# A change to a kernel

A Trainium2 kernel in raw Bass. Each change is traced through the code before it is run; then its result is given, and at the end why.

## The inputs

From the reference program:

~~~python
kernel_name = 'mk_gnn_preln_d2_gnn_r8_118a41'
~~~

The reference program's inputs, by name, type and shape:

~~~text
x: float32 [12500, 128]
src: int32 [200000]
dst: int32 [200000]
edge_attr_50: float32 [200000, 50]
L0_gnn_W_rel: float32 [128, 128]
L0_gnn_W_root: float32 [128, 128]
L0_gnn_b_rel: float32 [128]
L1_gnn_We1: float32 [50, 128]
L1_gnn_be1: float32 [128]
L1_gnn_We2: float32 [128, 128]
L1_gnn_be2: float32 [128]
L1_gnn_Wn1: float32 [128, 128]
L1_gnn_bn1: float32 [128]
L1_gnn_Wn2: float32 [128, 128]
L1_gnn_bn2: float32 [128]
~~~

## The kernel

This version passes the check below. Parts that the changes do not touch are left out, as marked.

~~~python
from contextlib import ExitStack
import concourse.bass as bass
from concourse import mybir
F32 = mybir.dt.float32
I32 = mybir.dt.int32
ALU = mybir.AluOpType
ACT = mybir.ActivationFunctionType
AX = mybir.AxisListType
P = 128
N_NODES = 12500
N_EDGES = 200000
D = 128
D_EDGE = 50
EPS = 1e-5
TB = 4
BLOCK = TB * P
N_BLOCKS = -(-N_EDGES // BLOCK)
U = 17
ITERS = N_BLOCKS // U
assert ITERS * U == N_BLOCKS
GROUPS = -(-N_NODES // BLOCK)
N_PAD = GROUPS * BLOCK
# ... lines 23 to 32 stand in the diff
H_SETS = 5
assert GROUPS % H_SETS == 0
H_BY_ACT = (3, 4)
LATE = GROUPS - (ITERS - 1)
LATE_STEPS = -(-GROUPS // LATE)
assert LATE > 0 and BASE_MAX > N_NODES and LATE * LATE_STEPS - GROUPS < LATE
def build(nc, x, src_cols, dst_cols, dst_blocks, ef_blocks, w_rel_t, w_root_t, b_rel, we1, be1, we2, be2,
          wn1, bn1, wn2, bn2, out):
    h_rows = nc.dram_tensor("h_rows", (N_PAD, D), F32, kind="Internal").ap()
    h1_rows = nc.dram_tensor("h1_rows", (N_PAD, D), F32, kind="Internal").ap()
    y_rows = nc.dram_tensor("y_rows", (N_PAD, D), F32, kind="Internal").ap()
    lo_dram = nc.dram_tensor("lo_dram", (P, BLOCKS_PAD // P), I32, kind="Internal").ap()
    hi_dram = nc.dram_tensor("hi_dram", (P, BLOCKS_PAD // P), I32, kind="Internal").ap()
    def node_group(rows, g):
        return rows.rearrange("(g t p) f -> g p t f", t=TB, p=P)[bass.ds(g, 1)].rearrange("g p t f -> p (g t) f")
    with ExitStack() as ctx:
        def sb(name, shape, dt=F32):
            return ctx.enter_context(nc.sbuf_tensor(name, shape, dt))
        def bank(name):
            return ctx.enter_context(nc.psum_tensor(name, [P, TB * P], F32))
        def sem(name):
            return ctx.enter_context(nc.semaphore(name))
        agg = [sb("agg0", [P, N_PAD]), sb("agg1", [P, N_PAD])]
        rows = sb("rows", [P, U, TB, D])
        onehot = sb("onehot", [P, 2, GB * TB, P])
        idx = sb("idx", [P, U * TB], I32)
# ... lines 59 to 66 stand in the diff
        lo_sb = sb("lo_sb", [P, BLOCKS_PAD // P], I32)
        hi_sb = sb("hi_sb", [P, BLOCKS_PAD // P], I32)
        base_all = sb("base_all", [P, BLOCKS_PAD], I32)
        hi_row = sb("hi_row", [1, BLOCKS_PAD], I32)
        sum_base = sb("sum_base", [P, N_SUMS], I32)
        sum_hi = sb("sum_hi", [1, N_SUMS], I32)
        base_row = sb("base_row", [1, N_SUMS], I32)
        diff_row = sb("diff_row", [1, N_SUMS], I32)
        due_row = sb("due_row", [1, N_SUMS], I32)
# ... lines 76 to 82 stand in the diff
        iota_i = sb("iota_i", [P, P], I32)
        part_i = sb("part_i", [P, 1], I32)
        iota_f = sb("iota_f", [P, P])
        part_f = sb("part_f", [P, 1])
        ident = sb("ident", [P, P])
        eps = sb("eps", [P, 1])
        w_rel_sb, w_root_sb = sb("w_rel_sb", [D, D]), sb("w_root_sb", [D, D])
        we1_sb, we2_sb = sb("we1_sb", [D_EDGE, D]), sb("we2_sb", [D, D])
        wn1_sb, wn2_sb = sb("wn1_sb", [D, D]), sb("wn2_sb", [D, D])
        be1_col, be2_col, bn1_col = sb("be1_col", [D, 1]), sb("be2_col", [D, 1]), sb("bn1_col", [D, 1])
        b_rel_all, bn2_all = sb("b_rel_all", [P, D]), sb("bn2_all", [P, D])
        e_stats, e_mv = sb("e_stats", [P, U, TB, 6]), sb("e_mv", [P, U, TB, 2])
        e_std, e_rstd, e_shift = sb("e_std", [P, U, TB]), sb("e_rstd", [P, U, TB]), sb("e_shift", [P, U, TB])
        n_stats, n_mv = sb("n_stats", [P, LATE, TB, 6]), sb("n_mv", [P, LATE, TB, 2])
        n_std, n_rstd = sb("n_std", [P, LATE, TB]), sb("n_rstd", [P, LATE, TB])
        n_shift = sb("n_shift", [P, LATE, TB])
        xs, ys = sb("xs", [P, LATE, TB, D]), sb("ys", [P, LATE, TB, D])
        def node_sets(name, k):
            return [sb(name, [P, TB, D])[:, :, :]] + [rows[:, (LATE - 1) * k + r, :, :] for r in range(LATE - 1)]
        def flat(sets):
            return [s.rearrange("p t f -> p (t f)") for s in sets]
        node_work = sb("node_work", [P, 3, BLOCK])
        def work_sets(k):
            return [node_work[:, k, :].rearrange("p (t f) -> p t f", t=TB),
                    *(rows[:, (LATE - 1) * k + r, :, :] for r in range(LATE - 1))]
        hs, h1s = work_sets(0)[0], work_sets(1)
# ... lines 109 to 125 stand in the diff
        h_x = [xs[:, 0, :, :], xs[:, 1, :, :], xs[:, 2, :, :], hs, h1s[0]]
        h_out = [ys[:, 0, :, :], ys[:, 1, :, :], ys[:, 2, :, :],
                 *(s.rearrange("p (t f) -> p t f", t=TB) for s in (hT[0], aggT[0]))]
        h_turn = [*hid_ps, *ew_ps]
        assert LATE <= 3
        s_idx_a, s_idx_b = sem("s_idx_a"), sem("s_idx_b")
        s_dst, s_blk, s_lo_out, s_hi_out = sem("s_dst"), sem("s_blk"), sem("s_lo_out"), sem("s_hi_out")
        s_lohi, s_lohi_back = sem("s_lohi"), sem("s_lohi_back")
        s_wts = sem("s_wts")
        s_iota, s_const, s_setup, s_plan = sem("s_iota"), sem("s_const"), sem("s_setup"), sem("s_plan")
        s_ident, s_pass = sem("s_ident"), sem("s_pass")
        s_rows = [[sem(f"s_rows{l}_{g}") for g in range(G)] for l in range(2)]
# ... lines 138 to 144 stand in the diff
        s_hid, s_silu, s_ew, s_msg = sem("s_hid_done"), sem("s_silu"), sem("s_ew_done"), sem("s_msg")
        s_ew_t, s_weights = sem("s_ew_turned"), sem("s_weights")
        s_nx, s_nT, s_nbias = sem("s_nx"), sem("s_nT"), sem("s_nbias")
        s_nx1 = sem("s_nx1")
        s_nbn, s_nstats, s_nstd, s_nrecip = sem("s_nbn"), sem("s_nstats"), sem("s_nstd"), sem("s_nrecip")
        s_nshift = sem("s_nshift")
        s_no, s_nh1, s_ny, s_h1_out, s_y_out = sem("s_no"), sem("s_nh1"), sem("s_ny"), sem("s_h1_out"), sem("s_y_out")
        s_my, s_mhid, s_msilu, s_mo, s_mbias = sem("s_my"), sem("s_mhid"), sem("s_msilu"), sem("s_mo"), sem("s_mbias")
        s_mout, s_out = sem("s_mout"), sem("s_out")
        s_hx = [sem(f"s_hx{r}") for r in range(H_SETS)]
        s_hbn, s_hstats, s_hstd, s_hrecip = sem("s_hbn"), sem("s_hstats"), sem("s_hstd"), sem("s_hrecip")
        s_hshift, s_hh, s_hturn = sem("s_hshift"), sem("s_hh"), sem("s_hturn")
        s_hcopy = [sem(f"s_hcopy{r}") for r in range(H_SETS)]
        s_hstore = [sem(f"s_hstore{r}") for r in range(H_SETS)]
        block = ctx.enter_context(nc.Block())
        N_WTS = 11
        def blocks_of(g):
            return range(g * GB, min((g + 1) * GB, U))
        def landed(i, g):
            share = 16 * TB * len(blocks_of(g))
# ... lines 165 to 172 stand in the diff
        def load_plan(eng):
            eng.wait_ge(s_plan, 1)
            most = -(-N_PAD // P) + 1
            passes0 = eng.value_load(plan[0:1, 0:1], min_val=1, max_val=most * -(-MAX_RUNS // R))
            n_late = eng.value_load(plan[0:1, 1:2], min_val=1, max_val=LATE_STEPS)
            passes1 = eng.value_load(plan[0:1, 2:3], min_val=1, max_val=most)
            return passes0, passes1, n_late
        def loop_group(it):
            return (it + (GROUPS - 1)) % GROUPS
        def late_groups(j):
            return [(j * LATE + (GROUPS - LATE + r)) % GROUPS for r in range(LATE)]
        def side_by_side(updates):
            for u in sorted(updates[0]):
                for steps in updates:
                    steps[u]()
        def updates(layer, passes, n_late):
            return passes * (ITERS - 1 + layer) + n_late * LATE
        @block.sync
        def _(sp):
            def load_idx(it, first, last, s):
                sp.dma_start(idx[:, first * TB:last * TB],
                             src_cols[:, bass.ds(it * (U * TB) + first * TB, (last - first) * TB)]).then_inc(s, 16)
# ... lines 195 to 200 left out
            def store_h(k, r):
                hold(sp, s_hh, k * H_SETS + (r + 1))
# ... lines 203 to 208 left out
            for dst, b in ((b_rel_all, b_rel), (bn2_all, bn2)):
                sp.dma_start(dst[:, :], b.to_broadcast([P, D])).then_inc(s_wts, 16)
# ... lines 211 to 215 left out
            sp.dma_start(base_all[:, :], lo_row.to_broadcast([P, BLOCKS_PAD])).then_inc(s_lohi_back, 16)
# ... lines 217 to 225 left out
            for r in range(H_SETS):
                hold(sp, s_hstore[r], 16 * (GROUPS // H_SETS + 1))
            hold(sp, s_hturn, GROUPS)
            passes0, passes1, n_late = load_plan(sp)
            def node_x(groups, n):
                hold(sp, s_ny, n + 1)
                for r, g in enumerate(groups):
                    sp.dma_start(xs[:, r, :, :], node_group(x, g)).then_inc(s_nx, 16)
            def next_idx(layer, i, it):
                for g in range(HALF // GB):
                    hold(sp, s_rows[layer][g], landed(i, g))
                load_idx(it + 1, 0, HALF, s_idx_a)
                for g in range(HALF // GB, G):
                    hold(sp, s_rows[layer][g], landed(i, g))
# ... lines 240 to 247 left out
            hold(sp, s_y_out, updates(0, passes0, n_late) * 16)
            def node_y(groups, n):
                hold(sp, s_mout, n + 1)
# ... lines 251 to 258 left out
                node_y(late_groups(j), passes1 * ITERS + j * LATE)
        @block.gpsimd
        def _(pool):
            nc.gpsimd.iota(iota_i[:, :], pattern=[[1, P]], base=0, channel_multiplier=0)
            nc.gpsimd.iota(part_i[:, :], pattern=[[0, 1]], base=0, channel_multiplier=1)
            nc.gpsimd.iota(due_row[:, :], pattern=[[BLOCK, ITERS], [0, G]], base=0,
                           channel_multiplier=0).then_inc(s_iota, 1)
            passes_so_far = pool.alloc_register("passes_so_far")
            pool.reg_mov(passes_so_far, 1)
            def gather(layer, table, i, loads):
                for g in range(G):
                    if g == 0:
                        hold(pool, s_idx_a, loads * 16 + 16)
# ... lines 272 to 278 stand in the diff
                        for t in range(TB):
                            j = u * TB + t
                            pool.indirect_dma_start(
                                out=rows[:, u, t, :], out_offset=None, in_=table,
                                in_offset=bass.IndirectOffsetOnAxis(ap=idx[:, j:j + 1], axis=0),
                            ).then_inc(s_rows[layer][g], 16)
            with pool.Fori(0, passes_so_far) as p:
                gather(0, x, p * ITERS, p * ITERS)
                for r in range(H_SETS):
                    hold(pool, s_hstore[r], 16 * (GROUPS // H_SETS + 1))
                with pool.Fori(1, ITERS) as it:
                    i = p * ITERS + it
                    gather(0, h_rows, i, i)
                hold(pool, s_plan, 1)
                pool.reg_load(passes_so_far, plan[0:1, 0:1])
            passes0, passes1, n_late = load_plan(pool)
            hold(pool, s_h1_out, updates(0, passes0, n_late) * 16)
            hold(pool, s_ny, updates(0, passes0, n_late) + 1)
# ... lines 297 to 301 left out
        def _(pe):
            pe.sem_inc(s_seg[1], G)
            pe.sem_inc(s_weights, 1)
            for r in range(H_SETS):
                pe.sem_inc(s_hstore[r], 16)
                pe.sem_inc(s_hcopy[r], 1)
            pe.wait_ge(s_ident, 1)
            pe.wait_ge(s_run, 1)
            pe.matmul(node[:, 0:P], scratch[:, 0:P], ident[:, :], start=True, stop=True).then_inc(s_run_max, 1)
            with pe.Fori(0, GROUPS // H_SETS) as k:
                for r in range(H_SETS):
                    n = k * H_SETS + r
                    pe.wait_ge(s_hcopy[r], k + 1)
                    pe.wait_ge(s_hh, n + 1)
                    for t in range(TB):
                        tr = pe.transpose(h_turn[r][:, t * P:(t + 1) * P], h_out[r][:, t, :], ident[:, :])
                    tr.then_inc(s_hturn, 1)
            for r in range(H_SETS):
                hold(pe, s_hcopy[r], GROUPS // H_SETS + 1)
# ... lines 321 to 329 stand in the diff
                g, k = u // GB, u % GB
                if k == 0:
# ... lines 332 to 338 stand in the diff
            def node_update0(n, r):
                def product():
                    pe.wait_ge(s_nT, n + 1)
                    for t in range(TB):
                        o = node_o[r][:, t * D:(t + 1) * D]
# ... lines 344 to 350 stand in the diff
                with pe.Fori(1, ITERS) as it:
                    i = p * ITERS + it
                    steps = node_update0(p * (ITERS - 1) + it - 1, 0)
                    for g in range(G):
                        if g in steps:
                            steps[g]()
                        run_sums(i, g)
            hold(pe, s_acc[0], passes0 * N_SUMS + 1)
            with pe.Fori(0, n_late) as j:
                side_by_side([node_update0(passes0 * (ITERS - 1) + j * LATE + r, r) for r in range(LATE)])
            def edge_hidden(i, u, freed):
                g, k = u // GB, u % GB
                if freed is not None:
                    hold(pe, s_weights, freed + 1)
# ... lines 365 to 368 left out
            def edge_weights(i, u):
                pe.wait_ge(s_silu, i * U + (u + 1))
                pe.matmul(hid_ps[u % 3][:, :], we2_sb[:, :], hidden[:, u % 2, :], start=True, stop=True
                          ).then_inc(s_ew_t, 1)
            def edge_turned(i, u):
                pe.wait_ge(s_weights, i * U + (u + 2))
                for t in range(TB):
                    tr = pe.transpose(ew_ps[u % 2][:, t * P:(t + 1) * P], weights[:, u % 2, t * P:(t + 1) * P],
                                      ident[:, :])
                tr.then_inc(s_ew, 1)
            def node_update1(g, n, r, acc_done):
                def hidden_layer():
                    hold(pe, s_mout, n - r + 1)
                    hold(pe, s_acc[1], acc_done)
                    pe.matmul(node_t[r][:, :], wn1_sb[:, :], agg[1][:, bass.ds(g * BLOCK, BLOCK)],
                              start=True, stop=True).then_inc(s_mhid, 1)
                def product():
                    pe.wait_ge(s_msilu, n + 1)
                    for t in range(TB):
                        mm = pe.matmul(node_o[r][:, t * D:(t + 1) * D], hT[r][:, t * P:(t + 1) * P], wn2_sb[:, :],
                                       start=True, stop=True)
                    mm.then_inc(s_mo, 1)
                return {4: hidden_layer, 7: product}
# ... lines 392 to 419 left out
            hold(pe, s_weights, passes1 * ITERS * U + 2)
            hold(pe, s_silu, passes1 * ITERS * U + 2)
            with pe.Fori(0, n_late) as j:
                side_by_side([node_update1(g, passes1 * ITERS + j * LATE + r, r, passes1 * N_SUMS + 1)
                              for r, g in enumerate(late_groups(j))])
        @block.scalar
        def _(act):
            act.wait_ge(s_const, 1)
            with act.Fori(0, GROUPS // H_SETS) as k:
# ... lines 429 to 445 left out
                for r in H_BY_ACT:
                    act.wait_ge(s_hturn, k * H_SETS + (r + 1))
                    nc.scalar.activation(h_table[:, bass.ds(k * (H_SETS * BLOCK) + r * BLOCK, BLOCK)],
# ... lines 449 to 451 left out
            for r in range(H_SETS):
                hold(act, s_hcopy[r], GROUPS // H_SETS + 1)
            for r in range(H_SETS):
                hold(act, s_hstore[r], 16 * (GROUPS // H_SETS + 1))
# ... lines 456 to 458 left out
            def edge_relu(n, u):
                act.wait_ge(s_shift, n + (u + 1))
                for t in range(TB):
                    op = nc.scalar.activation(rows[:, u, t, :], rows[:, u, t, :], ACT.Relu,
# ... lines 463 to 473 left out
            def node_update0(g, n, r, acc_done, issued):
                def turned():
                    nc.scalar.activation(hT[r], h_table[:, bass.ds(g * BLOCK, BLOCK)], ACT.Copy)
                    act.wait_ge(s_acc[0], acc_done)
                    nc.scalar.activation(aggT[r], agg[0][:, bass.ds(g * BLOCK, BLOCK)],
# ... lines 479 to 499 left out
            hold(act, s_acc[0], passes0 * N_SUMS + 1)
            with act.Fori(0, n_late) as j:
                n = passes0 * (ITERS - 1) + j * LATE
                side_by_side([node_update0(g, n + r, r, passes0 * N_SUMS + 1, n + LATE)
# ... lines 504 to 514 left out
            def load_ef(it, g):
                first, blocks = g * GB, len(blocks_of(g))
                act.dma_start(ef[g % 2][:, 0:blocks, :],
                              ef_blocks[bass.ds(it * U + first, blocks)].rearrange("k c e -> c k e")
                              ).then_inc(s_ef[g % 2], 16)
            def edge_silu(i, u):
                act.wait_ge(s_hid, i * U + (u + 1))
                nc.scalar.activation(hidden[:, u % 2, :], hid_ps[u % 3][:, :], ACT.Silu,
# ... lines 523 to 530 left out
            with act.Fori(0, passes1) as p:
                with act.Fori(0, ITERS) as it:
                    i = p * ITERS + it
                    steps = node_update1(loop_group(it), i, 0, i + 1)
                    for u in range(U):
                        g = u // GB
                        if u == blocks_of(g)[-1]:
# ... lines 538 to 540 left out
                        else:
                            edge_silu(i + 1, 0)
                        edge_weights(i, u)
                        if u in steps:
                            steps[u]()
            edge_silu(passes1 * ITERS, 1)
            edge_weights(passes1 * ITERS, 0)
            hold(act, s_ew, passes1 * ITERS * U)
            for b in range(2):
                hold(act, s_ef[b], passes1 * (8 * G * ITERS) + 16)
            with act.Fori(0, n_late) as j:
                n = passes1 * ITERS + j * LATE
                side_by_side([node_update1(g, n + r, r, n + LATE) for r, g in enumerate(late_groups(j))])
# ... lines 554 to 560 stand in the diff
            dve.sem_inc(s_mout, 1)
            v.memset(eps[:, :], EPS).then_inc(s_const, 1)
            dve.wait_ge(s_iota, 1)
            v.tensor_copy(iota_ps, iota_i[:, :])
            v.tensor_copy(iota_f[:, :], iota_i[:, :])
            v.tensor_copy(part_f[:, :], part_i[:, :]).then_inc(s_setup, 1)
            dve.wait_ge(s_setup, 1)
            v.tensor_scalar(ident[:, :], iota_f[:, :], part_f[:, 0:1], None, ALU.is_equal).then_inc(s_ident, 1)
            dve.wait_ge(s_blk, 16)
            v.tensor_reduce(lo_sb[:, :], blk_sb[:, :, :], AX.X, ALU.min).then_inc(s_lohi, 1)
            v.tensor_reduce(hi_sb[:, :], blk_sb[:, :, :], AX.X, ALU.max).then_inc(s_lohi, 1)
            def stats_of(src, u, s_part, part, s_all):
                for t in range(TB):
                    op = v.bn_stats(e_stats[:, u, t, :], src[:, t, :])
                op.then_inc(s_part, 1)
                hold(dve, s_part, part)
# ... lines 577 to 579 left out
            def shift_of(u, s_root, s_inverse, s_done, count):
                dve.wait_ge(s_root, count)
                v.reciprocal(e_rstd[:, u, :], e_std[:, u, :]).then_inc(s_inverse, 1)
                dve.wait_ge(s_inverse, count)
                v.scalar_tensor_tensor(e_shift[:, u, :], e_mv[:, u, :, 0], -1.0, e_rstd[:, u, :],
                                       ALU.mult, ALU.mult).then_inc(s_done, 1)
            dve.wait_ge(s_dst, 16)
            dst_flat = dst_sb[:, :, :].rearrange("p k t -> p (k t)")
            by_group = run_of.rearrange("p (i e) -> p i e", e=U * TB)[:, :, bass.ds(0, G, step=GB * TB)]
            keep_start = scratch.rearrange("p (i e) -> p i e", e=U * TB)[:, :, bass.ds(0, G, step=GB * TB)]
            v.tensor_scalar(dst_flat, dst_flat, 1.0, None, ALU.add)
# ... lines 591 to 598 left out
            v.tensor_tensor_scan(run_of, scratch, run_of, 0.0, ALU.mult, ALU.add).then_inc(s_setup, 1)
            dve.wait_ge(s_setup, 5)
            v.tensor_reduce(run_last[:, :], run_of, AX.X, ALU.max).then_inc(s_setup, 1)
            dve.wait_ge(s_setup, 6)
            v.tensor_copy(scratch[:, 0:P], run_last[:, :].to_broadcast([P, P])).then_inc(s_run, 1)
            v.memset(agg[0][:, :], 0.0)
            dve.wait_ge(s_lohi_back, 32)
            def reduce_sums(dst, per_block, op):
                by_iter = per_block[:, 0:N_BLOCKS].rearrange("p (i u) -> p i u", u=U)
                out = dst[:, :].rearrange("p (i g) -> p i g", g=G)
                full = (G - 1) * GB
                v.tensor_reduce(out[:, :, 0:G - 1], by_iter[:, :, 0:full].rearrange("p i (g k) -> p i g k", k=GB),
                                AX.X, op)
                return v.tensor_reduce(out[:, :, G - 1], by_iter[:, :, full:U], AX.X, op)
            def run_targets(n):
# ... lines 614 to 620 stand in the diff
                    v.tensor_reduce(out[:, :, 0:G - 1], per_run[:, :, 0:full].rearrange(
# ... lines 622 to 632 stand in the diff
            reduce_sums(sum_hi, hi_row, ALU.max)
            v.memset(base_off[:, :], 0.0)
            v.memset(run_first[:, :], 0.0)
            v.tensor_copy(run_now, iota_f[:, 0:R]).then_inc(s_setup, 1)
            dve.wait_ge(s_setup, 8)
            v.tensor_scalar(sum_base1[:, :], sum_base[:, :], 1.0, None, ALU.add)
            v.tensor_copy(base_row[:, :], sum_base[0:1, :])
            v.tensor_tensor(diff_row[:, :], sum_hi[:, :], sum_base[0:1, :], ALU.subtract).then_inc(s_setup, 1)
            dve.wait_ge(s_setup, 9)
            v.tensor_reduce(span[:, 0:1], diff_row[:, :], AX.X, ALU.max).then_inc(s_setup, 1)
            dve.wait_ge(s_setup, 10)
            v.tensor_tensor(diff_row[:, :], sum_base[0:1, :], due_row[:, :], ALU.subtract).then_inc(s_setup, 1)
            v.tensor_scalar(plan[:, 2:3], span[:, 0:1], 7, None, ALU.arith_shift_right).then_inc(s_setup, 1)
            dve.wait_ge(s_setup, 12)
            v.tensor_reduce(span[:, 1:2], diff_row[:, :], AX.X, ALU.min).then_inc(s_setup, 1)
            dve.wait_ge(s_setup, 13)
            v.tensor_scalar(plan[:, 2:3], plan[:, 2:3], 1.0, None, ALU.add)
            v.tensor_scalar(span[:, 1:2], span[:, 1:2], 0.0, 1.0 - LATE_STEPS, ALU.is_ge, ALU.mult).then_inc(s_setup, 1)
            dve.wait_ge(s_setup, 14)
            v.tensor_scalar(plan[:, 1:2], span[:, 1:2], float(LATE_STEPS), None, ALU.add)
            dve.wait_ge(s_run_max, 1)
            v.tensor_reduce(run_last[:, :], node[:, 0:P], AX.X, ALU.max).then_inc(s_setup, 1)
            dve.wait_ge(s_setup, 15)
            v.tensor_scalar(run_turns[:, :], iota_f[0:1, 0:-(-MAX_RUNS // R)], float(R), run_last[0:1, 0:1],
                            ALU.mult, ALU.is_le).then_inc(s_setup, 1)
            dve.wait_ge(s_setup, 16)
            v.tensor_reduce(run_wrap[0:1, :], run_turns[:, :], AX.X, ALU.add).then_inc(s_setup, 1)
            dve.wait_ge(s_setup, 17)
            v.tensor_tensor(plan[:, 0:1], plan[:, 2:3], run_wrap[0:1, :], ALU.mult).then_inc(s_plan, 1)
            run_targets(0)
            with dve.Fori(0, GROUPS // H_SETS) as k:
# ... lines 664 to 666 left out
                def copy_h(r):
                    dve.wait_ge(s_hturn, k * H_SETS + (r + 1))
                    v.tensor_copy(h_table[:, bass.ds(k * (H_SETS * BLOCK) + r * BLOCK, BLOCK)],
# ... lines 670 to 678 left out
            def window_targets():
                full = (G - 1) * GB * TB
                dst = dst_sb[:, :, :].rearrange("p (i u) t -> p i (u t)", u=U)
                rel = dst_rel[:, 0:N_BLOCKS, :].rearrange("p (i u) t -> p i (u t)", u=U)
                base = sum_base1[:, :].rearrange("p (i g) -> p i g", g=G)
                v.tensor_tensor(rel[:, :, 0:full].rearrange("p i (g e) -> p i g e", g=G - 1),
                                dst[:, :, 0:full].rearrange("p i (g e) -> p i g e", g=G - 1),
                                base[:, :, 0:G - 1].unsqueeze(3).to_broadcast([P, ITERS, G - 1, GB * TB]),
                                ALU.subtract)
                return v.tensor_tensor(rel[:, :, full:U * TB], dst[:, :, full:U * TB],
                                       base[:, :, G - 1:G].to_broadcast([P, ITERS, U * TB - full]), ALU.subtract)
            def next_turn(n):
                v.tensor_scalar(run_first[:, :], run_first[:, :], float(R), None, ALU.add).then_inc(s_pass, 1)
# ... lines 692 to 694 left out
                v.tensor_scalar(base_step[:, :], run_wrap[:, :], float(P), None, ALU.mult)
                v.tensor_scalar(run_wrap[:, :], run_wrap[:, :], -1.0, 1.0, ALU.mult, ALU.add).then_inc(s_pass, 1)
                dve.wait_ge(s_pass, n + 3)
                v.tensor_tensor(run_first[:, :], run_first[:, :], run_wrap[:, :], ALU.mult)
                v.tensor_tensor(base_off[:, :], base_off[:, :], base_step[:, :], ALU.add)
                v.tensor_scalar(base_row[:, :], base_row[:, :], base_step[0:1, 0:1], float(BASE_MAX), ALU.add,
                                ALU.min).then_inc(s_pass, 1)
                dve.wait_ge(s_pass, n + 4)
                v.tensor_scalar(run_now, iota_f[:, 0:R], run_first[:, 0:1], None, ALU.add).then_inc(s_pass, 1)
                dve.wait_ge(s_pass, n + 5)
                run_targets(n + 5)
            def next_pass(n):
                v.tensor_scalar(dst_rel[:, :, :], dst_rel[:, :, :], float(P), None, ALU.subtract)
                v.tensor_scalar(base_row[:, :], base_row[:, :], float(P), float(BASE_MAX), ALU.add,
                                ALU.min).then_inc(s_pass, 1)
                dve.wait_ge(s_pass, n)
            def one_hot(it, g):
                tiles = len(blocks_of(g)) * TB
                return v.tensor_tensor(
                    onehot[:, g % 2, 0:tiles, :],
                    iota_ps.unsqueeze(1).to_broadcast([P, tiles, P]),
# ... lines 716 to 751 stand in the diff
                stats_of(rows[:, u, :, :], u, s_bn, p * U + (u + 1), s_stats)
            def edge_shift(p, u):
                shift_of(u, s_std, s_recip, s_shift, p * U + (u + 1))
            def node_stats(n, r):
                for t in range(TB):
                    op = v.bn_stats(n_stats[:, r, t, :], xs[:, r, t, :])
                op.then_inc(s_nbn, 1)
                hold(dve, s_nbn, n + 1)
                for t in range(TB):
                    op = v.bn_aggr(n_mv[:, r, t, :], n_stats[:, r, t, :])
                op.then_inc(s_nstats, 1)
            def node_shift(n, r):
                dve.wait_ge(s_nstd, n + 1)
                v.reciprocal(n_rstd[:, r, :], n_std[:, r, :]).then_inc(s_nrecip, 1)
                dve.wait_ge(s_nrecip, n + 1)
                v.scalar_tensor_tensor(n_shift[:, r, :], n_mv[:, r, :, 0], -1.0, n_rstd[:, r, :],
                                       ALU.mult, ALU.mult).then_inc(s_nshift, 1)
            def node_update0(n, r, loaded):
                def x1():
                    dve.wait_ge(s_no, n + 1)
                    o = node_o[r][:, :].rearrange("p (t f) -> p t f", t=TB)
                    v.tensor_tensor(o, o, b_rel_all[:, :].unsqueeze(1).to_broadcast([P, TB, D]),
                                    ALU.add).then_inc(s_nbias, 1)
                    dve.wait_ge(s_nbias, n + 1)
                    dve.wait_ge(s_nx, loaded * 16)
                    v.tensor_tensor(xs[:, r, :, :], o, xs[:, r, :, :], ALU.add).then_inc(s_nx1, 1)
                    dve.wait_ge(s_nx1, n + 1)
                    node_stats(n, r)
                def y():
                    dve.wait_ge(s_nh1, n + 1)
# ... lines 782 to 791 stand in the diff
                for u in range(U):
                    g = u // GB
                    if u + 2 < U:
                        edge_stats(p, u + 2)
                    if u + 1 < U:
# ... lines 797 to 819 stand in the diff
                n = passes0 * (ITERS - 1) + j * LATE
                side_by_side([node_update0(n + r, r, n + LATE) for r in range(LATE)])
            hold(dve, s_nT, updates(0, passes0, n_late))
            v.memset(agg[1][:, :], 0.0)
            window_targets()
            v.tensor_copy(base_row[:, :], sum_base[0:1, :]).then_inc(s_setup, 1)
            dve.wait_ge(s_setup, 18)
            def message(i, u):
                dve.wait_ge(s_ew, i * U + (u + 1))
                if u % GB == 0:
                    dve.wait_ge(s_rows[1][u // GB], landed(i, u // GB))
                ew = ew_ps[u % 2][:, :].rearrange("p (t f) -> p t f", t=TB)
                v.tensor_tensor(rows[:, u, :, :], ew, rows[:, u, :, :], ALU.mult).then_inc(s_msg, 1)
            def node_update1(n, r, loaded):
                def result():
                    dve.wait_ge(s_mo, n + 1)
                    o = node_o[r][:, :].rearrange("p (t f) -> p t f", t=TB)
                    v.tensor_tensor(o, o, bn2_all[:, :].unsqueeze(1).to_broadcast([P, TB, D]),
                                    ALU.add).then_inc(s_mbias, 1)
                    dve.wait_ge(s_mbias, n + 1)
                    dve.wait_ge(s_my, loaded * 16)
                    v.tensor_tensor(xs[:, r, :, :], o, ys[:, r, :, :], ALU.add).then_inc(s_mout, 1)
                return {10: result}
            def edge_blocks(i, it, first):
                steps = node_update1(i, 0, i + 1)
                for u in range(U):
                    g, k = u // GB, u % GB
# ... lines 847 to 855 stand in the diff
                        steps[u]()
            with dve.Fori(0, passes1) as p:
                one_hot(0, 0)
# ... lines 859 to 865 stand in the diff
                n = passes1 * ITERS + j * LATE
                side_by_side([node_update1(n + r, r, n + LATE) for r in range(LATE)])
def kernel(x, src, dst, edge_attr_50, L0_gnn_W_rel, L0_gnn_W_root, L0_gnn_b_rel, L1_gnn_We1, L1_gnn_be1,
           L1_gnn_We2, L1_gnn_be2, L1_gnn_Wn1, L1_gnn_bn1, L1_gnn_Wn2, L1_gnn_bn2):
    import numpy as np
    import concourse.bacc as bacc
    from concourse.bass_utils import run_bass_kernel_spmd as run
    edges_pad = N_BLOCKS * BLOCK
    x_pad = np.zeros((N_PAD, D), np.float32)
    x_pad[:N_NODES] = x
    src_pad = np.zeros(edges_pad, np.int32)
    src_pad[:N_EDGES] = src
    dst_pad = np.full(BLOCKS_PAD * BLOCK, N_NODES, np.int32)
# ... lines 879 to 882 left out
    for first in range(0, N_BLOCKS, U):
        for g in range(0, U, GB):
            tiles = min(GB, U - g) * TB
            order.append((first + g) * BLOCK + np.arange(P * tiles).reshape(P, tiles).T.ravel())
# ... lines 887 to 889 left out
    arrays = {
# ... lines 891 to 894 left out
        "ef_blocks": np.concatenate([ef_cols, ef_cols[:2 * GB]]),
# ... lines 896 to 910 left out
~~~

## The check

Each version is built for the chip and then run in the instruction-level simulator with its race detector on. The run must end, and the outputs must be finite and agree with the reference within bounds. A version can fail by a data race, a semaphore race, a deadlock, NaN or inf, wrong values, a read of memory that it has not written, or a refusal by the build. The simulator fills memory that was never written with NaN and refuses most reads of bytes that still belong to an earlier tile.

## Change 1, to the kernel above

~~~diff
--- before.py
+++ after.py
@@ -23,10 +23,12 @@
 BLOCKS_PAD = 512
 BASE_MAX = N_PAD - P
 HALF = 9
+HALF_G = 3
 GB = 3
 R = 3
 MAX_RUNS = GB * TB
-RUN_STEPS = 2 * R
+LAG = 2
+SUM_BUFS = 3
 G = -(-U // GB)
 N_SUMS = ITERS * G
 assert G % 2 == 0 and HALF % GB == 0 and U == (G - 1) * GB + 2
@@ -59,8 +61,8 @@
         dst_sb = sb("dst_sb", [P, N_BLOCKS, TB], I32)
         dst_rel = sb("dst_rel", [P, N_BLOCKS + GB, TB])
         run_slots = onehot[:, :, :, :].rearrange("p a b c -> p (a b) c")
-        run_hot = [run_slots[:, R * k:R * k + R, :] for k in range(2)]
-        run_sum = [run_slots[:, R * (2 + k):R * (2 + k) + R, :] for k in range(2)]
+        run_hot = [run_slots[:, R * g:R * g + R, :] for g in range(G)]
+        run_hots = [run_slots[:, R * HALF_G * b:R * HALF_G * (b + 1), :] for b in range(2)]
         scratch = run_slots.rearrange("p s c -> p (s c)")[:, 0:N_BLOCKS * TB]
         run_of = dst_rel[:, 0:N_BLOCKS, :].rearrange("p k t -> p (k t)")
         blk_sb = agg[1][:, 0:BLOCKS_PAD // P * BLOCK].bitcast(I32).rearrange("p (c e) -> p c e", e=BLOCK)
@@ -76,7 +78,7 @@
         span = sb("span", [1, 2], I32)
         plan = sb("plan", [1, 3], I32)
         sum_base1 = sb("sum_base1", [P, N_SUMS], I32)
-        run_dst = sb("run_dst", [P, N_SUMS, R])
+        run_dst = sb("run_dst", [P, N_SUMS + HALF_G, R])
         run_first, run_last, run_wrap = sb("run_first", [P, 1]), sb("run_last", [P, 1]), sb("run_wrap", [P, 1])
         base_off, base_step = sb("base_off", [P, 1]), sb("base_step", [P, 1])
         run_turns = sb("run_turns", [1, 4])
@@ -109,17 +111,21 @@
         hT, aggT = flat(node_sets("hT", 3)), flat(work_sets(2))
         ef = [sb("ef_a", [D_EDGE, GB, BLOCK])[:, :, :], node_work[0:D_EDGE, :, :]]
         hidden = sb("hidden", [P, 2, BLOCK])
+        run_sum = [run_slots[:, R * G:R * G + R, :], run_slots[:, R * (G + 1):R * (G + 1) + R, :],
+                   hidden[:, 0, 0:R * P].rearrange("p (r f) -> p r f", f=P)]
+        assert R * (G + 2) == 2 * GB * TB and G == 2 * HALF_G and LAG < SUM_BUFS
         consts_ps = bank("consts_ps")
         iota_ps = consts_ps[:, 0:P]
         run_now = consts_ps[:, P:P + R]
-        run_mask = consts_ps[:, 2 * P:2 * P + R * GB * TB].rearrange("p (r e) -> p r e", r=R)
+        run_mask = consts_ps[:, 2 * P:2 * P + R * U * TB].rearrange("p (r e) -> p r e", r=R)
         seg_ps = bank("seg")
         wide = ctx.enter_context(nc.psum_tensor("wide", [P, GB * BLOCK], F32))
         picked = wide[:, :].rearrange("p (e f) -> p e f", f=D)
         hid_ps = [wide[:, k * BLOCK:(k + 1) * BLOCK] for k in range(3)]
         ew_ps = [bank("ew_a"), bank("ew_b")]
         node = bank("node")
-        seg = [[seg_ps, ew_ps[0]], [seg_ps, seg_ps]]
+        run_seg = [seg_ps, ew_ps[0], ew_ps[1]]
+        assert G % len(run_seg) == 0
         node_t, node_o = [node, hid_ps[0], ew_ps[0]], [node, hid_ps[1], ew_ps[1]]
         weights = agg[0][:, 0:2 * BLOCK].rearrange("p (b e) -> p b e", e=BLOCK)
         h_table = agg[1]
@@ -138,7 +144,8 @@
         s_seg = [sem("s_seg_done0"), sem("s_seg_done1")]
         s_acc = [sem("s_acc_done0"), sem("s_acc_done1")]
         s_run, s_run_max = sem("s_run"), sem("s_run_max")
-        s_mask, s_sum = sem("s_mask"), sem("s_sum")
+        s_mask = sem("s_mask")
+        s_pick, s_sum = [sem(f"s_pick{r}") for r in range(R)], [sem(f"s_sum{r}") for r in range(R)]
         s_bn, s_recip = sem("s_bn"), sem("s_recip")
         s_stats, s_std, s_shift, s_h = sem("s_stats"), sem("s_std"), sem("s_shift"), sem("s_h")
         s_ef = [sem("s_ef_a"), sem("s_ef_b")]
@@ -165,8 +172,6 @@
             return i * share + share
         def summed(i, g):
             return i * G + (G + g + 1)
-        def runs_summed(i, g):
-            return (i * G + (G + g + 1)) * RUN_STEPS + 1
         def hold(eng, s, value):
             eng.wait_ge(s, value)
             eng.nop(nofuse=True)
@@ -272,7 +277,7 @@
                     if g == HALF // GB:
                         hold(pool, s_idx_b, loads * 16 + 16)
                     if layer == 0:
-                        hold(pool, s_sum, runs_summed(i, g) - RUN_STEPS * G)
+                        hold(pool, s_pick[R - 1], i * G + (g + 1))
                     else:
                         hold(pool, s_seg[1], i * G + (g + 1))
                     for u in blocks_of(g):
@@ -321,9 +326,9 @@
             passes0, passes1, n_late = load_plan(pe)
             pe.wait_ge(s_wts, 16 * N_WTS)
             def run_sums(i, g):
-                pe.wait_ge(s_sum, runs_summed(i, g))
+                pe.wait_ge(s_sum[R - 1], i * G + (G + g + 2))
                 for r in range(R):
-                    mm = pe.matmul(seg[0][g % 2][:, 0:P], run_sum[g % 2][:, r, :], run_hot[g % 2][:, r, :],
+                    mm = pe.matmul(run_seg[g % 3][:, 0:P], run_sum[g % SUM_BUFS][:, r, :], run_hot[g][:, r, :],
                                    start=(r == 0), stop=(r == R - 1))
                 mm.then_inc(s_seg[0], 1)
             def segment_sum(i, u):
@@ -332,7 +337,7 @@
                     pe.wait_ge(s_acc[1], i * G + (g + 1))
                 last = u == blocks_of(g)[-1]
                 for t in range(TB):
-                    mm = pe.matmul(seg[1][g % 2][:, 0:P], rows[:, u, t, :], onehot[:, g % 2, k * TB + t, :],
+                    mm = pe.matmul(seg_ps[:, 0:P], rows[:, u, t, :], onehot[:, g % 2, k * TB + t, :],
                                    start=(k == 0 and t == 0), stop=(last and t == TB - 1))
                 if last:
                     mm.then_inc(s_seg[1], 1)
@@ -344,7 +349,7 @@
                         pe.matmul(o, hT[r][:, t * P:(t + 1) * P], w_root_sb[:, :], start=True, stop=False)
                         mm = pe.matmul(o, aggT[r][:, t * P:(t + 1) * P], w_rel_sb[:, :], start=False, stop=True)
                     mm.then_inc(s_no, 1)
-                return {1: product}
+                return {2: product}
             with pe.Fori(0, passes0) as p:
                 for g in range(G):
                     run_sums(p * ITERS, g)
@@ -554,7 +559,12 @@
         @block.vector
         def _(dve):
             v = nc.vector
-            dve.sem_inc(s_sum, RUN_STEPS * G + 1)
+            for r in range(R):
+                dve.sem_inc(s_pick[r], G)
+                dve.sem_inc(s_sum[r], G + (r == R - 1))
+            dve.sem_inc(s_seg[0], G + LAG)
+            done = dve.alloc_register("sums_done")
+            dve.reg_mov(done, G)
             dve.sem_inc(s_acc[0], 1)
             dve.sem_inc(s_acc[1], 1)
             dve.sem_inc(s_ny, 1)
@@ -614,7 +624,7 @@
                 per_run = scratch.rearrange("p (i e) -> p i e", e=U * TB)
                 full = (G - 1) * GB * TB
                 for r in range(R):
-                    out = run_dst[:, :, r].rearrange("p (i g) -> p i g", g=G)
+                    out = run_dst[:, 0:N_SUMS, r].rearrange("p (i g) -> p i g", g=G)
                     v.scalar_tensor_tensor(scratch, run_of, run_now[:, r:r + 1], dst_flat,
                                            ALU.is_equal, ALU.mult).then_inc(s_pass, 1)
                     dve.wait_ge(s_pass, n + (2 * r + 1))
@@ -622,11 +632,11 @@
                         "p i (g e) -> p i g e", g=G - 1), AX.X, ALU.max)
                     v.tensor_reduce(out[:, :, G - 1], per_run[:, :, full:U * TB], AX.X, ALU.max).then_inc(s_pass, 1)
                     dve.wait_ge(s_pass, n + (2 * r + 2))
-                v.tensor_tensor(run_dst[:, :, :], run_dst[:, :, :],
+                v.tensor_tensor(run_dst[:, 0:N_SUMS, :], run_dst[:, 0:N_SUMS, :],
                                 sum_base1[:, :].unsqueeze(2).to_broadcast([P, N_SUMS, R]),
                                 ALU.subtract).then_inc(s_pass, 1)
                 dve.wait_ge(s_pass, n + (2 * R + 1))
-                v.tensor_scalar(run_dst[:, :, :], run_dst[:, :, :], base_off[:, 0:1], None,
+                v.tensor_scalar(run_dst[:, 0:N_SUMS, :], run_dst[:, 0:N_SUMS, :], base_off[:, 0:1], None,
                                 ALU.subtract).then_inc(s_pass, 1)
                 dve.wait_ge(s_pass, n + (2 * R + 2))
             reduce_sums(sum_base, base_all, ALU.min).then_inc(s_setup, 1)
@@ -716,36 +726,47 @@
                     dst_rel[:, bass.ds(it * U + g * GB, tiles // TB), :].rearrange("p k t -> p (k t)").unsqueeze(2)
                     .to_broadcast([P, tiles, P]),
                     ALU.is_equal)
-            def run_sums(i, it, g):
+            def masks(it):
+                v.tensor_tensor(run_mask,
+                                dst_rel[:, bass.ds(it * U, U), :].rearrange("p k t -> p (k t)")
+                                .unsqueeze(1).to_broadcast([P, R, U * TB]),
+                                run_now.unsqueeze(2).to_broadcast([P, R, U * TB]),
+                                ALU.is_equal).then_inc(s_mask, 1)
+            def one_hots(it, b):
+                slots = R * HALF_G
+                v.tensor_tensor(run_hots[b], iota_ps.unsqueeze(1).to_broadcast([P, slots, P]),
+                                run_dst[:, bass.ds(it * G + b * HALF_G, HALF_G), :].rearrange("p g r -> p (g r)")
+                                .unsqueeze(2).to_broadcast([P, slots, P]), ALU.is_equal)
+            def run_sums(g):
+                dve.reg_add(done, done, 1)
                 tiles = len(blocks_of(g)) * TB
                 first = g * GB
-                done = runs_summed(i, g) - RUN_STEPS
-                dve.wait_ge(s_sum, done)
-                v.tensor_tensor(run_mask[:, :, 0:tiles],
-                                dst_rel[:, bass.ds(it * U + first, tiles // TB), :].rearrange("p k t -> p (k t)")
-                                .unsqueeze(1).to_broadcast([P, R, tiles]),
-                                run_now.unsqueeze(2).to_broadcast([P, R, tiles]),
-                                ALU.is_equal).then_inc(s_mask, 1)
-                v.tensor_tensor(run_hot[g % 2], iota_ps.unsqueeze(1).to_broadcast([P, R, P]),
-                                run_dst[:, bass.ds(it * G + g, 1), :].rearrange("p g r -> p (g r)").unsqueeze(2)
-                                .to_broadcast([P, R, P]), ALU.is_equal)
-                dve.wait_ge(s_mask, i * G + (g + 1))
                 for r in range(R):
-                    if r > 0:
-                        dve.wait_ge(s_sum, done + 2 * r)
+                    dve.wait_ge(s_sum[(r + R - 1) % R], done)
                     v.tensor_tensor(picked[:, 0:tiles, :],
                                     rows[:, first:first + tiles // TB, :, :].rearrange("p k t f -> p (k t) f"),
-                                    run_mask[:, r, 0:tiles].unsqueeze(2).to_broadcast([P, tiles, P]),
-                                    ALU.mult).then_inc(s_sum, 1)
-                    dve.wait_ge(s_sum, done + (2 * r + 1))
-                    v.tensor_reduce(run_sum[g % 2][:, r, :], picked[:, 0:tiles, :].rearrange("p e f -> p f e"),
-                                         AX.X, ALU.add).then_inc(s_sum, 1)
-            def add_window(layer, i, it, g):
-                base = dve.value_load(base_row[0:1, bass.ds(it * G + g, 1)], min_val=0, max_val=BASE_MAX)
-                window = agg[layer][:, bass.ds(base, P)]
-                dve.wait_ge(s_acc[layer], i * G + (g + 1))
-                dve.wait_ge(s_seg[layer], i * G + (g + 1) if layer == 0 else summed(i, g))
-                v.tensor_tensor(window, seg[layer][g % 2][:, 0:P], window, ALU.add).then_inc(s_acc[layer], 1)
+                                    run_mask[:, r, first * TB:first * TB + tiles].unsqueeze(2)
+                                    .to_broadcast([P, tiles, P]),
+                                    ALU.mult).then_inc(s_pick[r], 1)
+                    dve.wait_ge(s_pick[r], done)
+                    v.tensor_reduce(run_sum[g % SUM_BUFS][:, r, :], picked[:, 0:tiles, :].rearrange("p e f -> p f e"),
+                                    AX.X, ALU.add).then_inc(s_sum[r], 1)
+            def add_runs(g, base, value):
+                window = agg[0][:, bass.ds(base, P)]
+                dve.wait_ge(s_seg[0], value)
+                v.tensor_tensor(window, run_seg[g % 3][:, 0:P], window, ALU.add).then_inc(s_acc[0], 1)
+            def window_bases(first, count):
+                return nc.values_load_multi_w_load_instructions(
+                    base_row[0:1, bass.ds(first, count)], engines=(mybir.EngineType.DVE,), min_val=0, max_val=BASE_MAX,
+                    skip_runtime_bounds_check_because="base_row holds node numbers clamped to BASE_MAX")[1]
+            def window_base(it, g):
+                return window_bases(it * G + g, 1)[0]
+            def add_window(i, it, g):
+                base = window_base(it, g)
+                window = agg[1][:, bass.ds(base, P)]
+                dve.wait_ge(s_acc[1], i * G + (g + 1))
+                dve.wait_ge(s_seg[1], summed(i, g))
+                v.tensor_tensor(window, seg_ps[:, 0:P], window, ALU.add).then_inc(s_acc[1], 1)
             def edge_stats(p, u):
                 if u % GB == 0:
                     dve.wait_ge(s_rows[0][u // GB], landed(p * ITERS, u // GB))
@@ -782,10 +803,14 @@
                     v.tensor_tensor(ys[:, r, :, :], xs[:, r, :, :], h1s[r], ALU.add).then_inc(s_ny, 1)
                 return {3: x1, 4: lambda: node_shift(n, r), 5: y}
             v.memset(dst_rel[:, N_BLOCKS:N_BLOCKS + GB, :], 0.0)
+            v.memset(run_dst[:, N_SUMS:N_SUMS + HALF_G, :], 0.0)
             hold(dve, s_hh, GROUPS)
             for r in range(H_SETS):
                 hold(dve, s_hcopy[r], GROUPS // H_SETS + 1)
             with dve.Fori(0, passes0) as p:
+                masks(0)
+                one_hots(0, 0)
+                one_hots(0, 1)
                 edge_stats(p, 0)
                 edge_stats(p, 1)
                 edge_shift(p, 0)
@@ -797,23 +822,36 @@
                         edge_shift(p, u + 1)
                     if u == blocks_of(g)[-1]:
                         dve.wait_ge(s_h, p * U + (u + 1))
-                        run_sums(p * ITERS, 0, g)
-                        if g > 0:
-                            add_window(0, p * ITERS, 0, g - 1)
+                        if g == 0:
+                            hold(dve, s_mask, p * ITERS + 1)
+                        run_sums(g)
+                        if g >= LAG:
+                            add_runs(g - LAG, window_base(0, g - LAG), done)
+                    if u == blocks_of(HALF_G + 1)[-1]:
+                        one_hots(1, 0)
                 with dve.Fori(1, ITERS) as it:
                     i = p * ITERS + it
                     n = p * (ITERS - 1) + it - 1
+                    masks(it)
+                    window_at = window_bases(it * G - LAG, G)
+                    landed_full = dve.snap(landed(i, 0))
+                    landed_last = dve.snap(landed(i, G - 1))
                     steps = node_update0(n, 0, n + 1)
                     for g in range(G):
-                        dve.wait_ge(s_rows[0][g], landed(i, g))
-                        run_sums(i, it, g)
-                        if g > 0:
-                            add_window(0, i, it, g - 1)
-                        else:
-                            add_window(0, i - 1, it - 1, G - 1)
+                        if g == 0:
+                            hold(dve, s_mask, i + 1)
+                        dve.wait_ge(s_rows[0][g], landed_full if g < G - 1 else landed_last)
+                        run_sums(g)
+                        add_runs((g + G - LAG) % G, window_at[g], done)
+                        if g == LAG - 1:
+                            one_hots(it, 1)
+                        if g == HALF_G + 1:
+                            one_hots(it + 1, 0)
                         if g in steps:
                             steps[g]()
-                add_window(0, p * ITERS + (ITERS - 1), ITERS - 1, G - 1)
+                for g in range(G - LAG, G):
+                    hold(dve, s_acc[0], (p + 1) * N_SUMS - G + (g + 1))
+                    add_runs(g, window_base(ITERS - 1, g), (p + 1) * N_SUMS + (g + LAG + 1))
                 dve.wait_ge(s_acc[0], p * N_SUMS + (N_SUMS + 1))
                 next_turn(p * (2 * R + 7) + (2 * R + 2))
             with dve.Fori(0, n_late) as j:
@@ -847,9 +885,9 @@
                     message(i, u)
                     if k == 0:
                         if g > 0:
-                            add_window(1, i, it, g - 1)
+                            add_window(i, it, g - 1)
                         elif not first:
-                            add_window(1, i - 1, it - 1, G - 1)
+                            add_window(i - 1, it - 1, G - 1)
                     if k == 1:
                         one_hot(it + (g + 1) // G, (g + 1) % G)
                     if u in steps:
@@ -859,7 +897,7 @@
                 edge_blocks(p * ITERS, 0, True)
                 with dve.Fori(1, ITERS) as it:
                     edge_blocks(p * ITERS + it, it, False)
-                add_window(1, p * ITERS + (ITERS - 1), ITERS - 1, G - 1)
+                add_window(p * ITERS + (ITERS - 1), ITERS - 1, G - 1)
                 dve.wait_ge(s_acc[1], p * N_SUMS + (N_SUMS + 1))
                 next_pass(passes0 * (2 * R + 7) + (2 * R + 2) + p + 1)
             with dve.Fori(0, n_late) as j:
~~~

### Trace

1. Hunks in order.
- Constants: `HALF_G = 3`, `LAG = 2`, `SUM_BUFS = 3`; `RUN_STEPS` goes.
- `run_hot` has one set per g, `run_hots` two halves; `run_dst` gains 3 entries.
- `run_sum` has three buffers, one in `hidden`; `run_mask` covers an iteration; `run_seg` spans three banks.
- `s_sum` splits into `s_pick[r]` and `s_sum[r]`; `runs_summed` goes.
- Pool waits on `s_pick[2]`; PE waits on `s_sum[2]`; layer 1 uses `seg_ps`; the product moves from step 1 to 2.
- DVE gets new seeds, register `done`, sliced `run_targets`, `masks`, `one_hots`, a new `run_sums`, `add_runs` and batched base loads.
- The two layer 0 loops, the tail and the `add_window` calls change.

2. Sizes. N_BLOCKS = 391 = 23*17, so ITERS = 23, G = 6, N_SUMS = 138. `onehot` has 24 slots: hot sets take 0..17, `run_sum` takes 18..20 and 21..23. The third sum uses 384 of 512 elements of `hidden[:, 0]`. The asserts give 3*8 = 24, 6 = 2*3 and 2 < 3. `run_mask` takes 3*68 = 204 elements from 256, ending at 460 inside the 512-word bank. `run_dst` grows 36 bytes. Five more semaphores are added, and the printed lists stay below the 256 on the core, of which some are reserved.

3. Semaphore counts, with n = i*6+g. `done` starts at 6 and is n+7 during sum n. `s_sum[2]` starts at 7 and reads 7+n before sum n, so the r=0 wait is met exactly by sum n-1. For r=1 and r=2 the wait on `s_sum[r-1]` at n+7 needs this sum's preceding reduce, since those start at 6. `s_pick[r]` reaches n+7 with this pick. `picked` is therefore neither read early nor overwritten before its reduce finishes.

4. PE waits for `i*G + (G + g + 2)` = n+8, which `s_sum[2]` reaches after sum n: 8 at n=0, 77 at n=69, 145 at n=137. Closed exactly.

5. Pool waits for `s_pick[2]` at n+1. At n=0..5 the seed 6 suffices. At n=6 it needs 7, the last pick of sum 0, the last reader of those rows. The reduce reads only `picked`, so releasing rows at the pick is sound.

6. `s_seg[0]` is seeded with 8 by DVE and incremented by PE. Can the two increments race? PE first increments after `s_sum[2]` reaches 8, which DVE raises after its seeds; the printed waiter is DVE itself. `add_runs` during sum n handles n-2 and waits for n+7; PE finishing n-2 gives 8+(n-1) = n+7. The tail value for g=4, p=0 is 138+7 = 145 for n=136: 8+137 = 145. For g=5 it is 146. All agree.

7. PSUM reuse. PE writes bank n%3 after sum n is reduced. `add_runs` for n-3 was issued during step n-1, before sum n; the Trainium skill's PSUM page says the VectorE queue is strict FIFO, and the increment comes from a later completed DVE instruction. While PE writes n, DVE may read n-2, another bank. At a pass start g=3 reuses bank 0 after sum 0 was added at g=2. No bank collision. Index agreement across iterations holds because 6%3 = 0.

8. `run_sum` reuse: sum n overwrites n-3, whose PE reads DVE waited for inside `add_runs` at step n-1. `hidden[:, 0]` is next written by ACT's `edge_silu` in layer 1 behind `s_hid`, raised by PE after all its layer 0 matmuls. Closed.

9. Hot sets. At pass start both halves are filled, after the tail waited for sum 5 of the last iteration. `one_hots(1, 0)` comes after step g=4 and its add of sum 2, so PE has read sets 0..2. `one_hots(it, 1)` comes at g=1 after adding the previous sum 5, so sets 3..5 are free, and it precedes use at g=3. `one_hots(it + 1, 0)` at g=4 follows sum 2. At it=22 it reads `run_dst` 138..140, exactly the memset pad. PE's `s_sum[2]` wait follows each write. The first pass's scratch was read by PE before `s_run_max`, which DVE waited for.

10. Masks. `masks(it)` follows the previous picks, each waited through `s_pick`. `s_mask` receives one increment per iteration; holds ask p*23+1 and i+1. Its inputs are SBUF `dst_rel` and PSUM `run_now`: one PSUM tensor input, fp32 output, legal for VectorE. `one_hots` likewise has one PSUM input.

11. The window add drops its `s_acc` wait. Does add n-1 read a window that add n-2 may still be writing? The Trainium skill's VectorE page warns that DRAIN does not make a same-engine read-after-write safe. Between the two adds lies a whole `run_sums`, issued after the first add, with waits for its picks and its first two reduces to complete. FIFO completion covers the older add. In the tail, where no sum intervenes, `hold(dve, s_acc[0], ...)` asks (p+1)*138-6+g+1: 137 for g=4 at p=0, being seed 1 plus 136 adds. That closes it; g=5 asks 138.

12. Bases. Window list starts at it*6-2: entry 0 at it=1 is index 4, matching `(0+4)%6` = 4; entry 5 is index 9, sum 3 of this iteration. At it=22 the range is 130..135. `base_row` was completed under `s_setup` or `s_pass` waits. `landed_full` is i*192+192 for g=0..4, `landed_last` i*128+128. The register API is deliberate, though exact acceptance of `done` by `wait_ge` is not shown.

13. Deadlock by lag. The add of the previous iteration's last sum now falls at g=1. The ACT update waits on `s_acc[0]`, with its loop argument left out. If it is i*6+1, DVE reaches it at g=1, PE's product at g=2 waits for ACT, and DVE needs its result only at g=3. Before that DVE adds sums 0 and 1: sum 0 precedes the product on PE, and sum 1 too. No cycle.

14. Late updates use ew banks only after PE holds `s_acc[0]` at passes0*138+1, so all banks are drained. Product at step 2 writes `node`; PE has by then waited for sums issued after the previous x1. Layer 1 had `seg[1]` as the same bank twice, so its substitution is identical.

15. Every count agrees. The riskiest access is the agg[0] read-modify-write without its own wait, closed by the `s_pick`/`s_sum` waits between adds and the tail's hold. The remaining doubts are left-out ACT arguments and the register calls. The forecast is a pass.

Verdict before the run: it passes the check (chance of passing: 82 in 100).

### Result

The version passed the check. It also gave the right result on a Trainium2 chip.

## Why change 1 passed

A near version failed with a data race:

~~~text
RaceCondition: Single-core race (core 0)
READ(agg0) without proper synchronization with prior op WRITE(agg0) which is DVE instruction #1804, but this READ is only synchronized with DVE instructions through #1802.
Prior Instruction I-3671 : DVE TensorTensor out=[dt.float32@agg0_set:R[DVE_tmp_3674][[12800, 128], [1, 128]]] in=[dt.float32@seg_set:[[512, 128], [1, 128]], dt.float32@agg0_set:R[DVE_tmp_3674][[12800, 128], [1, 128]]] op=AluOpType.add  update:S[s_acc_done0]++1
[cut]
~~~

From that version to this one:

~~~diff
--- before.py
+++ after.py
@@ -851,4 +851,5 @@
                             steps[g]()
                 for g in range(G - LAG, G):
+                    hold(dve, s_acc[0], (p + 1) * N_SUMS - G + (g + 1))
                     add_runs(g, window_base(ITERS - 1, g), (p + 1) * N_SUMS + (g + LAG + 1))
                 dve.wait_ge(s_acc[0], p * N_SUMS + (N_SUMS + 1))
~~~

The easiest place to break is the read-modify-write of `agg[0]`. `add_runs` reads and writes a window whose base is known only at run time, and it no longer waits on `s_acc[0]`.

Inside the loops a whole `run_sums` lies between two adds. Its waits on `s_pick[r]` and `s_sum[r]` need DVE work issued after the older add, and VectorE is strict FIFO by the Trainium skill's PSUM page, so the older add is complete.

The tail has no `run_sums`. There `hold(dve, s_acc[0], (p + 1) * N_SUMS - G + (g + 1))` does the work. At p=0 it asks 137 for g=4, which is seed 1 plus the adds of sums 0 to 135. For g=5 it asks 138, which includes the add of sum 136. Waiting on `s_seg[0]` orders PE's product, but not the older add.

Without that line the near version failed: a DVE READ of `agg0` was synchronised through #1802, while the add writing `agg0` was #1804. The printed writer takes `seg`, which is `run_seg[0]`, so it is an add of g=0 or g=3, and of these only the g=3 add, the last add in the loop body, can be followed by another add with no `run_sums` between; the tail adds take `ew_a` and `ew_b`. The reader is not printed, but the next add after that one is the tail's g=4, and both tail adds lacked the wait. The rule comes from the message and from the skill's VectorE page, where DRAIN does not make a same-engine read-after-write safe. The near version on a chip: not run.

The trace in hindsight. The forecast was right. Step 11 decided it: it separated the loop, ordered by the `run_sums` waits, from the tail, ordered only by the hold, and its values 137 and 138 recount correctly. Step 13 rested on a guess at ACT's left-out `s_acc[0]` argument, "If it is i*6+1"; the completed run shows no deadlock with the real argument. The pass also settles step 12's doubt about the register calls: the build accepted `done` as a wait value.

To carry over. When a change delays accumulating adds and drops their completion wait, check the drain after the loop separately, because the intervening work that ordered the adds inside the loop is absent there.
